# A change to a kernel

A Trainium2 kernel in raw Bass. Each change is traced through the code before it is run; then its result is given, and at the end why.

## The inputs

From the reference program:

~~~python
kernel_name = 'mk_hybrid_d1_jaxref_r4_6f4303'
~~~

The reference program's inputs, by name, type and shape:

~~~text
L0_attn_a_x: float32 [2, 2048, 256]
L0_attn_a_Wk: float32 [256, 256]
L0_attn_a_Wv: float32 [256, 256]
L0_attn_a_Wq: float32 [256, 256]
L0_attn_a_Wout: float32 [256, 256]
L0_attn_a_W0: float32 [256, 256]
L0_attn_a_W1: float32 [256, 256]
L0_attn_a_Wg_decay: float32 [1, 256]
L0_attn_a_bg_decay: float32 [1]
L0_attn_a_Wg_lr: float32 [1, 256]
L0_attn_a_bg_lr: float32 [1]
L0_attn_a_Wg_mom: float32 [1, 256]
L0_attn_a_bg_mom: float32 [1]
L0_attn_b_W_dq: float32 [256, 64]
L0_attn_b_W_uq: float32 [64, 256]
L0_attn_b_W_dkv: float32 [256, 64]
L0_attn_b_W_uk: float32 [64, 256]
L0_attn_b_W_uv: float32 [64, 256]
L0_attn_b_W_o: float32 [256, 256]
L0_ffn_gamma: float32 [256]
L0_ffn_beta: float32 [256]
L0_ffn_w_q: float32 [2048, 256]
L0_ffn_keys: float32 [8, 64, 2, 128]
L0_ffn_key_in: float32 [4096, 256]
L0_ffn_key_out: float32 [4096, 256]
~~~

## The kernel

This version passes the check below. Parts that the changes do not touch are left out, as marked.

~~~python
from contextlib import ExitStack
import concourse.bass as bass
from concourse import mybir
F32, F16, BF16 = mybir.dt.float32, mybir.dt.float16, mybir.dt.bfloat16
U16 = mybir.dt.uint16
ALU, ACT, AX = mybir.AluOpType, mybir.ActivationFunctionType, mybir.AxisListType
P = 128
D = 256
DH = D // P
BATCH, SEQ = 2, 2048
T = BATCH * SEQ
BLK = 512
BT = BLK // P
NBLK = T // BLK
CH = 256
NCH = T // CH
LN_EPS = 1e-5
ONE = 1
class Chain:
    def __init__(self, eng, sem, base=0):
        self.eng, self.sem, self.base, self.n = eng, sem, base, 0
# ... lines 22 to 24 left out
    def wait(self):
        self.eng.wait_ge(self.sem, ONE + self.base + self.n)
# ... lines 27 to 35 left out
NY, AHEAD = 3, 3
# ... lines 37 to 42 left out
NX = NE // P
PS, PAIR = 16, 2
NS = P // PS
NG = NX // 2
HR, WR = 2, 2
# ... lines 48 to 50 left out
class FeatureNorm:
    LEAD = 5
    def __init__(self, nc, sem, ctx, tag, xt_dram, ident):
        def sb(name, shape, dt=F32):
            return ctx.enter_context(nc.sbuf_tensor(tag + "ln_" + name, shape, dt))
        self.nc, self.xt_dram, self.ident = nc, xt_dram, ident
        self.y = [sb(f"y{i}", [P, BT, D]) for i in range(NY)]
        self.xln, self.xt = ([sb(f"{n}{u}", [P, BT, D]) for u in range(2)] for n in ("xln", "xt"))
        self.xt = [x[:].rearrange("p t d -> p (t d)").rearrange("p (h b) -> p h b", h=DH) for x in self.xt]
        self.stats, self.mv = ([sb(f"{n}{u}", [P, BT, w]) for u in range(2)] for n, w in (("stats", 6), ("mv", 2)))
        self.var_eps, self.rstd = ([sb(f"{n}{u}", [P, BT]) for u in range(2)] for n in ("var_eps", "rstd"))
        self.tmp, self.gate = sb("tmp", [P, BT]), sb("gate", [P, 1])
        self.bn_st = sb("bn_st", [P, DH, NBLK, 6])
        self.pxt = [ctx.enter_context(nc.psum_tensor(f"{tag}ln_pxt{u}", [P, DH, BLK], F32)) for u in range(2)]
        self.y_ready, self.steps = sem(tag + "ln_y_ready"), sem(tag + "ln_steps")
        self.y_stored = [sem(f"{tag}ln_y_stored{i}") for i in range(NY)]
        self.xt_stored = [sem(f"{tag}ln_xt_stored{u}") for u in range(2)]
        self.var_ready, self.root_ready = sem(tag + "ln_var_ready"), sem(tag + "ln_root_ready")
        self.xln_ready, self.xt_ready = sem(tag + "ln_xln_ready"), sem(tag + "ln_xt_ready")
        self.xt_copied, self.counted = sem(tag + "ln_xt_copied"), sem(tag + "ln_counted")
    def rows_of(self, c):
        return self.y[c // 2 % NY][:, c % 2 * 2:c % 2 * 2 + 2, :]
    def wait_rows_free(self, dve, c):
        m = c // 2
        if c % 2 == 0 and m >= NY:
            dve.wait_ge(self.y_stored[m % NY], ONE + m // NY * 32)
            dve.wait_ge(self.xln_ready, ONE + m - NY + 1)
    def store_rows(self, sp, c, y_rows):
        sp.wait_ge(self.y_ready, ONE + c + 1)
        sp.dma_start(y_rows[:, c * 2:c * 2 + 2, :], self.rows_of(c)).then_inc(self.y_stored[c // 2 % NY], 16)
    def statistics(self, dve, chain, m):
        nc, u = self.nc, m % 2
        dve.wait_ge(self.y_ready, ONE + 2 * m + 2)
        if m >= 2:
            dve.wait_ge(self.xln_ready, ONE + m - 1)
# ... lines 86 to 93 left out
    def normalise(self, dve, chain, m):
# ... lines 95 to 102 left out
        last.then_inc(self.xln_ready, 1)
# ... lines 104 to 115 left out
    def tensor_step(self, pe, c):
        m = (c - 3) // 2
        if c % 2 and 0 <= m < NBLK:
            pe.wait_ge(self.xln_ready, ONE + m + 1)
# ... lines 120 to 126 left out
    def scalar_step(self, act, c):
# ... lines 128 to 132 left out
        if c % 2 == 0 and 0 <= m < NBLK:
            act.wait_ge(self.xt_ready, ONE + m + 1)
            if m >= 2:
                act.wait_ge(self.xt_stored[m % 2], ONE + m // 2 * 16 * (BLK // CH))
                act.wait_ge(self.counted, ONE + m - 1)
            self.nc.scalar.copy(self.xt[m % 2], self.pxt[m % 2][:]).then_inc(self.xt_copied, 1)
    def sync_step(self, sp, c):
        m = (c - 5) // 2
        if c % 2 and 0 <= m < NBLK:
            sp.wait_ge(self.xt_copied, ONE + m + 1)
            for k in range(BLK // CH):
                sp.dma_start(self.xt_dram[m * (BLK // CH) + k, :, :, :],
                             self.xt[m % 2][:, :, k * CH:(k + 1) * CH]).then_inc(self.xt_stored[m % 2], 16)
        self.load_ahead(sp, c)
    def wait_stored(self, sp):
        for u in range(2):
            sp.wait_ge(self.xt_stored[u], ONE + 16 * NBLK // 2 * (BLK // CH))
        for i in range(NY):
            sp.wait_ge(self.y_stored[i], ONE + 32 * len(range(i, NBLK, NY)))
def product_key_memory(nc, sem, tag, stage, x_dram, y_dram, xt_dram, ident, weights, gamma, beta):
    with ExitStack() as ctx:
        def sb(name, shape, dt=F32):
            return ctx.enter_context(nc.sbuf_tensor(tag + name, shape, dt))
        wct, kin_t, kout = weights
        scale = sb("scale", [P, DH])
        shift = sb("shift", [P, DH])
        hidden = [sb(f"hidden{i}", [P, NX, CH]) for i in range(2)]
        xt_in = sb("xt_in", [P, DH, CH])
        xt_loaded = sem(tag + "xt2_loaded")
        with ExitStack() as first:
            def fb(name, shape, dt=F32):
                return first.enter_context(nc.sbuf_tensor(tag + name, shape, dt))
            norm = FeatureNorm(nc, sem, first, tag, xt_dram, ident)
            bn_mv, bn_var = fb("bn_mv", [P, DH, 2]), fb("bn_var", [P, DH])
            bn_tmp, gb = fb("bn_tmp", [P, DH]), fb("gb", [P, 2, DH])
            gb_loaded, bn_steps = sem(tag + "gb_loaded"), sem(tag + "bn_steps")
            bn_var_ready, bn_root_ready = sem(tag + "bn_var_ready"), sem(tag + "bn_root_ready")
            def load_ahead(sp, c):
                if c == 1:
                    with nc.allow_non_contiguous_dma(reason="512 scalars"):
                        sp.dma_start(gb[:, 0, :], gamma.rearrange("(h p) -> p h", p=P)).then_inc(gb_loaded, 16)
                        sp.dma_start(gb[:, 1, :], beta.rearrange("(h p) -> p h", p=P)).then_inc(gb_loaded, 16)
                if c == XT_IN_AT:
                    sp.wait_ge(norm.xt_stored[0], ONE + 16 * (BLK // CH))
                    sp.dma_start(xt_in[:], xt_dram[0, :, :, :]).then_inc(xt_loaded, 16)
            def feature_root(act):
                act.wait_ge(bn_var_ready, ONE + 1)
                nc.scalar.activation(scale[:], bn_var[:], ACT.Sqrt).then_inc(bn_root_ready, 1)
            def feature_scales(dve):
                chain = Chain(dve, bn_steps)
                dve.wait_ge(norm.counted, ONE + NBLK)
                for dh in range(DH):
                    chain.mark(nc.vector.bn_aggr(bn_mv[:, dh, :], norm.bn_st[:, dh, :, :].rearrange("p b s -> p (b s)")))
                chain.wait()
                nc.vector.tensor_scalar_add(bn_var[:], bn_mv[:, :, 1], BN_EPS).then_inc(bn_var_ready, 1)
                dve.wait_ge(bn_root_ready, ONE + 1)
                chain.link(newton_reciprocal(nc, chain, scale[:], scale[:], bn_var[:], bn_tmp))
                dve.wait_ge(gb_loaded, ONE + 32)
                chain.link(nc.vector.tensor_tensor(scale[:], scale[:], gb[:, 0, :], ALU.mult))
                chain.link(nc.vector.tensor_tensor(bn_tmp[:], bn_mv[:, :, 0], scale[:], ALU.mult))
                chain.link(nc.vector.tensor_tensor(shift[:], gb[:, 1, :], bn_tmp[:], ALU.subtract))
            norm.load_ahead, norm.feature_root, norm.feature_scales = load_ahead, feature_root, feature_scales
            stage(norm)
        routed_experts(nc, sem, tag, x_dram, y_dram, xt_dram, ident, xt_in, wct, kin_t, kout, scale, shift,
                       xt_loaded, hidden)
def routed_experts(nc, sem, tag, x_dram, y_dram, xt_dram, ident, xt_in, wct, kin_t, kout, scale, shift, xt_loaded,
                   hidden):
    with ExitStack() as ctx:
        def sb(name, shape, dt=F32):
            return ctx.enter_context(nc.sbuf_tensor(tag + name, shape, dt))
        def pb(name, shape):
            return ctx.enter_context(nc.psum_tensor(tag + name, shape, F32))
        parts = [h[:].rearrange("p x t -> p (x t)").bitcast(F16).rearrange("p (x t k) -> p x t k", x=NX, k=2) for h in hidden]
        xt = [sb(f"xtc{b}", [P, 2, DH, CH], F16) for b in range(2)]
# ... lines 207 to 231 left out
        ring = [sb(f"weighted{i}", [P, NX * 2 * PS]) for i in range(WR)]
# ... lines 233 to 238 left out
        p_out = pb("p_out", [P, 2, D])
# ... lines 240 to 250 left out
        x_loaded, y_ready, y_stored = sem(tag + "xres_loaded"), sem(tag + "y_ready"), sem(tag + "y_stored")
# ... lines 252 to 254 left out
        def above(eng, s, value):
            if not isinstance(value, int) or value > 0:
                eng.wait_ge(s, ONE + value)
# ... lines 258 to 267 left out
        def _(pool):
# ... lines 269 to 272 left out
            def split_xt(c, slot):
                pool.wait_ge(xt_copied, ONE + c + 1)
                nc.gpsimd.tensor_tensor(xt[slot][:, 1, :, :], xt_in[:], xt[slot][:, 0, :, :], ALU.subtract).then_inc(xt_lo_ready, 1)
# ... lines 276 to 292 left out
        def _(sp):
            def load_xt(c):
                above(sp, xt_lo_ready, c)
                sp.dma_start(xt_in[:], xt_dram[bass.ds(c, 1), :, :, :].rearrange("c p h t -> (c p) h t")).then_inc(xt_loaded, 16)
            def load_x(c):
                above(sp, y_stored, c * 16)
                sp.dma_start(xres[:], x_view[:, bass.ds(c * 2, 2), :]).then_inc(x_loaded, 16)
            def store_y(c):
                sp.wait_ge(y_ready, ONE + c + 1)
# ... lines 302 to 400 left out
        def _(act):
            def normalise(c):
                act.wait_ge(xt_loaded, ONE + c * 16 + 16)
# ... lines 404 to 408 left out
            def copy_xt(c, slot):
                above(act, hid_ready, (c - 1) * NG)
                nc.scalar.copy(xt[slot][:, 0, :, :], xt_in[:]).then_inc(xt_copied, 1)
# ... lines 412 to 471 left out
        def _(dve):
# ... lines 473 to 570 left out
            def add_residual(c):
                dve.wait_ge(out_read, ONE + (c + 1) * NG)
                dve.wait_ge(x_loaded, ONE + c * 16 + 16)
                nc.vector.scalar_tensor_tensor(xres[:].rearrange("p u d -> p (u d)"), p_out[:].rearrange("p u d -> p (u d)"),
                                               1.0 / E_SCALE ** 2, xres[:].rearrange("p u d -> p (u d)"), ALU.mult, ALU.add).then_inc(y_ready, 1)
# ... lines 576 to 623 left out
            one_hots(0, 0, 0)
            one_hots(0, 0, 1)
            first_maxima(1, 1)
            assert chain.n == PICK_STEPS
            rounds(dve, one)
            add_residual(NCH - 1)
# ... lines 630 to 636 stand in the diff
    with ExitStack() as ctx:
        def sb(name, shape, dt=F32):
            return ctx.enter_context(nc.sbuf_tensor("mg_" + name, shape, dt))
        def ring(name, shape, n, dt=F32):
# ... lines 641 to 647 stand in the diff
        sig, a1, dsilu, err, d1, tmp = (ring(n, [P, D], WORK) for n in ("sig", "a1", "dsilu", "err", "d1", "tmp"))
        a1t, errt = ring("a1t", [P, DH, P], WORK), ring("errt", [P, DH, P], WORK)
        p_pre, p_a1t, p_err, p_errt, p_back = pb("pre"), pb("a1t"), pb("err"), pb("errt"), pb("back")
        p_grad1, p_grad0t = pb("grad1"), pb("grad0t")
        names = ("var_ready", "root_ready", "xln_ready", "x_turned", "xt_copied", "counted", "ln_steps", "pre_ready", "sig_ready", "a1_ready", "dsilu_ready", "a1t_turned", "a1t_ready",
                 "err_summed", "err_ready", "errt_turned", "errt_ready", "back_ready", "d1_ready", "grads_added")
        s = {n: sem("mg_" + n) for n in names}
        x_loaded, xt_stored = ([sem(f"mg_{n}{i}") for i in range(k)] for n, k in (("x_loaded", RX), ("xt_stored", RT)))
# ... lines 656 to 658 left out
        XG, SLOTS = 4, 4
        wq, keyrows = sb("wq", [P, 2 * NH, D]), sb("keyrows", [P, NH, KD])
        keys_t = sb("keys_t", [P, NH, NK, 2])
        kin, kout = ring("kin", [P, XG, D], SLOTS), ring("kout", [P, XG, D], SLOTS)
# ... lines 663 to 666 left out
        natural = {"W0": kin[0][:, 0:DH, :], "Wk": w["Wk"], "Wv": kin[0][:, DH:2 * DH, :], "W1": w["W1"], "Wout": kin[1][:, 0:DH, :]}
        turned = (("W0", "W0T", p_err, 1.0), ("Wk", "WkT", p_a1t, 1.0), ("Wv", "minusWvT", p_pre, -1.0), ("W1", "W1T", p_grad1, 1.0),
                  ("Wout", "WoutT", p_grad0t, 1.0))
        NGATE = 3
        wg, weighted, bias = sb("wg", [P, NGATE, DH]), sb("weighted", [P, NGATE, DH]), sb("bias", [P, NGATE])
        mean, gates = sb("mean", [P, DH, 2]), sb("gates", [P, NGATE])
        minus_lr, keep = sb("minus_lr", [P, 1]), sb("keep", [P, 1])
# ... lines 674 to 680 stand in the diff
        N_KEYT, N_WCT, N_KIN, N_KOUT = NH // 4, 4, DH * NX // XG, NX // XG
        FIRST_KIN = N_KEYT + N_WCT
        N_PREP, KOUT_AT = FIRST_KIN + N_KIN, 3
        assert N_PREP <= NT and (N_KOUT - 1) * KOUT_AT + 1 < NT
        block = ctx.enter_context(nc.Block())
        def above(eng, what, value):
            if value > 0:
                eng.wait_ge(what, ONE + value)
        def valid(n):
            return 0 <= n < NT
        def pipeline(step):
            for n in range(-LEAD, NT + 3):
# ... lines 693 to 699 left out
        def kout_item(n):
            return n // KOUT_AT if n % KOUT_AT == 0 and n // KOUT_AT < N_KOUT else None
        def kout_home(j, a):
            return kout_t[:, a, j * XG:(j + 1) * XG, :]
        @block.sync
        def _(sp):
# ... lines 706 to 712 stand in the diff
            def load_kin(j):
                above(sp, prep_taken, FIRST_KIN + DH * (j - SLOTS + 1) if j >= SLOTS else 0)
                sp.dma_start(kin[j % SLOTS][:], key_in.rearrange("(x y) d -> y x d", y=P)[:, j * XG:(j + 1) * XG, :]).then_inc(
                    kin_loaded[j % SLOTS], 16)
            def load_kout(j):
                above(sp, kout_lo, j - SLOTS + 1)
                sp.dma_start(kout[j % SLOTS][:], key_out.rearrange("(x y) d -> y x d", y=P)[:, j * XG:(j + 1) * XG, :]).then_inc(
                    kout_loaded[j % SLOTS], 16)
            for c in range(RX):
                load_x(c)
            for name in parameters:
                sp.dma_start(natural[name][:], parameters[name].rearrange("(h p) d -> p h d", p=P)).then_inc(w_loaded, 16)
            sp.dma_start(keyrows[:], keys.rearrange("h k s d -> (k s) h d")).then_inc(keys_loaded, 16)
            sp.dma_start(wq[:], w_q.rearrange("(b k) d -> k b d", k=P)).then_inc(keys_loaded, 16)
# ... lines 727 to 731 left out
            for n in range(-LEAD, NT + 3):
                if n % 2 == 0:
                    if RX <= n // 2 + 1 + RX < NCH:
                        load_x(n // 2 + 1 + RX)
# ... lines 736 to 744 left out
                if n == GATES_AT - 2:
                    sp.wait_ge(kout_lo, ONE + N_KOUT)
                    sp.dma_start(wq_rows, Wq.rearrange("(h p) d -> p h d", p=P)).then_inc(us["loaded"], 16)
                    with nc.allow_non_contiguous_dma(reason="768 scalars"):
                        for g in range(NGATE):
                            sp.dma_start(wg[:, g, :], gate_w[g].rearrange("o (h p) -> p (o h)", p=P)).then_inc(us["loaded"], 16)
                    sp.wait_ge(us["bias_zero"], ONE + 1)
                    for g in range(NGATE):
# ... lines 753 to 758 stand in the diff
            pool.wait_ge(ident_zero, ONE + 1)
            nc.gpsimd.affine_select(out=ident[:], in_=ident[:], compare_op=ALU.not_equal, fill=1.0, base=0,
                                    pattern=[[-1, P]], channel_multiplier=1).then_inc(ident_ready, 1)
        @block.tensor
        def _(pe):
            def turn_parameters():
                pe.wait_ge(ident_ready, ONE + 1)
                pe.wait_ge(w_loaded, ONE + 16 * len(turned))
                for name, _, bank, _ in turned:
                    for a in range(DH):
                        for b in range(DH):
                            last = nc.tensor.transpose(bank[:, b * D + a * P:b * D + (a + 1) * P],
                                                       natural[name][:, a, b * P:(b + 1) * P], ident[:])
                    last.then_inc(w_turned, 1)
                pe.wait_ge(w_copied, ONE + 1)
                for h in range(DH):
                    for m in range(DH):
                        last = nc.tensor.matmul(p_errt[:, h * D:(h + 1) * D], w["Wk"][:, m, h * P:(h + 1) * P], w["W0T"][:, m, :],
                                                start=m == 0, stop=m == DH - 1)
                last.then_inc(w_product, 1)
            def prepare(n):
                above(pe, prep_taken, n)
                if n < N_KEYT:
                    if n == 0:
                        pe.wait_ge(keys_loaded, ONE + 32)
                    for j in range(4):
                        last = nc.tensor.transpose(p_prep[:, j * P:(j + 1) * P], keyrows[:, 4 * n + j, :], ident[:])
# ... lines 786 to 790 left out
                else:
# ... lines 792 to 794 left out
                    for x in range(XG):
                        last = nc.tensor.transpose(p_prep[:, x * P:(x + 1) * P], kin[j % SLOTS][:, x, dh * P:(dh + 1) * P], ident[:])
                last.then_inc(prep_ready, 1)
            def tile(t):
                return xt[t // 2 % RT][:, :, t % 2 * P:t % 2 * P + P]
            def turn_rows(t):
                c = t // 2
                pe.wait_ge(s["xln_ready"], ONE + c + 1)
                above(pe, s["d1_ready"], t - 3)
                above(pe, s["xt_copied"], t)
                for h in range(DH):
                    last = nc.tensor.transpose(turned_rows[:, h * P:(h + 1) * P], xln[c % RL][:, t % 2, h * P:(h + 1) * P], ident[:])
                last.then_inc(s["x_turned"], 1)
            def step(n):
                m1, m2, m3 = (n - 1) % WORK, (n - 2) % WORK, (n - 3) % WORK
                if valid(n - 1):
                    pe.wait_ge(s["a1_ready"], ONE + n)
                    above(pe, s["a1t_ready"], n - 1)
                    for h in range(DH):
                        last = nc.tensor.transpose(p_a1t[:, h * P:(h + 1) * P], a1[m1][:, h * P:(h + 1) * P], ident[:])
                    last.then_inc(s["a1t_turned"], 1)
                if valid(n - 2):
                    pe.wait_ge(s["err_ready"], ONE + n - 1)
                    above(pe, s["errt_ready"], n - 2)
                    for h in range(DH):
                        last = nc.tensor.transpose(p_errt[:, h * P:(h + 1) * P], err[m2][:, h * P:(h + 1) * P], ident[:])
# ... lines 821 to 835 left out
                        last = nc.tensor.matmul(p_back[:, 0:D], errt[m2][:, h, :], w["W1"][:, h, :], start=h == 0, stop=h == DH - 1)
# ... lines 837 to 845 left out
                if valid(n - 3):
# ... lines 847 to 854 left out
                    last.then_inc(s["grads_added"], 1)
# ... lines 856 to 861 left out
            def sum_gates():
                pe.wait_ge(us["bias_loaded"], ONE + 16 * NGATE)
                pe.wait_ge(us["gate_in"], ONE + 1)
# ... lines 865 to 867 left out
                last.then_inc(us["gate_sum"], 1)
# ... lines 869 to 876 left out
            pe.wait_ge(us["grad0t_ready"], ONE + 1)
            products(p_g0, w["WkT"], grad0t).then_inc(us["g0_ready"], 1)
# ... lines 879 to 881 left out
            pe.wait_ge(us["loaded"], ONE + 16 * (NGATE + 1))
            products(p_first, wq_rows, w0n).then_inc(us["first_ready"], 1)
        @block.scalar
        def _(act):
# ... lines 886 to 897 left out
            def copy_tile(t):
                c = t // 2
                act.wait_ge(s["x_turned"], ONE + t + 1)
                if c >= RT:
                    act.wait_ge(s["err_summed"], ONE + 2 * (c - RT) + 2)
                    act.wait_ge(s["counted"], ONE + c - RT + 1)
                    act.wait_ge(xt_stored[c % RT], ONE + c // RT * 16)
# ... lines 905 to 915 left out
            def step(n):
# ... lines 917 to 936 left out
                if n == GATES_AT + 2:
                    act.wait_ge(us["gate_sum"], ONE + 1)
                    nc.scalar.activation(gates[:], p_gate, ACT.Sigmoid).then_inc(us["gate_ready"], 1)
            pipeline(step)
            act.wait_ge(s["grads_added"], ONE + NT)
            nc.scalar.copy(grad0t[:].rearrange("p h e -> p (h e)"), p_grad0t[:]).then_inc(us["grad0t_ready"], 1)
# ... lines 943 to 947 left out
        def _(dve):
# ... lines 949 to 957 left out
            def statistics(c):
                u = c % 2
                dve.wait_ge(x_loaded[c % RX], ONE + (c // RX + 1) * 16)
# ... lines 961 to 969 left out
            def normalise(c):
# ... lines 971 to 974 left out
                for t in range(2):
                    last = nc.vector.tensor_scalar(xln[c % RL][:, t, :], x[c % RX][:, t, :], mv[u][:, t, 0:1], rstd[u][:, t:t + 1],
                                                   ALU.subtract, ALU.mult)
                last.then_inc(s["xln_ready"], 1)
            def count(c):
                dve.wait_ge(s["xt_copied"], ONE + 2 * c + 2)
                for h in range(DH):
                    last = nc.vector.bn_stats(feature_stats[:, h, c, :], xt[c % RT][:, h, :])
# ... lines 983 to 987 left out
            def step(n):
                m, m1, m2 = n % WORK, (n - 1) % WORK, (n - 2) % WORK
                if valid(n):
                    dve.wait_ge(s["sig_ready"], ONE + n + 1)
                    above(dve, s["grads_added"], n - WORK + 1)
# ... lines 993 to 1020 left out
            def gate_sums():
                chain.mark(nc.vector.memset(ones, 1.0))
                chain.mark(nc.vector.memset(zero, 0.0))
                for h in range(DH):
                    chain.mark(nc.vector.bn_aggr(mean[:, h, :], feature_stats[:, h, :, :].rearrange("p b s -> p (b s)")))
                dve.wait_ge(us["loaded"], ONE + 16 * (NGATE + 1))
                chain.wait()
                nc.vector.tensor_tensor(weighted[:], wg[:], mean[:, :, 0].unsqueeze(1).to_broadcast([P, NGATE, DH]),
                                        ALU.mult).then_inc(us["gate_in"], 1)
            def take_gates():
                dve.wait_ge(us["gate_ready"], ONE + 1)
                chain.mark(nc.vector.tensor_scalar(keep[:], gates[:, 0:1], -1.0, 1.0, ALU.mult, ALU.add))
                chain.mark(nc.vector.tensor_scalar_mul(minus_lr[:], gates[:, 1:2], -ERR_SCALE))
                chain.mark(nc.vector.tensor_scalar(mom, zero, gates[:, 2:3], None, ALU.mult))
            def step_layer(grad, g, old, new, done):
                limit = GRAD_CLIP / ERR_SCALE
                chain.link(nc.vector.tensor_scalar(g, grad, -limit, limit, ALU.max, ALU.min))
                chain.link(nc.vector.scalar_tensor_tensor(g, g, minus_lr[:], flat(mom), ALU.mult, ALU.add))
                nc.vector.scalar_tensor_tensor(new, old, keep[:], g, ALU.mult, ALU.add).then_inc(done, 1)
            chain = Chain(dve, s["ln_steps"])
            nc.vector.memset(bias[:], 0.0).then_inc(us["bias_zero"], 1)
            pipeline(step)
            dve.wait_ge(s["grads_added"], ONE + NT)
# ... lines 1044 to 1062 stand in the diff
                eng.wait_ge(what, ONE + value)
        @block.sync
# ... lines 1065 to 1073 stand in the diff
                if c < NCH:
                    norm.store_rows(sp, c, out_rows)
                norm.sync_step(sp, c)
            norm.wait_stored(sp)
        @block.tensor
        def _(pe):
            def pre(c):
                u = c % 2
                pe.wait_ge(xt_loaded[c % AHEAD], ONE + (c // AHEAD + 1) * 16)
                above(pe, hid_ready, c - 1)
                for eh in range(DH):
                    for h in range(DH):
                        last = nc.tensor.matmul(p_pre[u][:, eh, :], first_w[:, h, eh * P:(eh + 1) * P], xt[c % AHEAD][:, h, :],
                                                start=h == 0, stop=h == DH - 1)
                last.then_inc(pre_ready, 1)
            def out(c):
                u = c % 2
                pe.wait_ge(hid_ready, ONE + c + 1)
                above(pe, norm.y_ready, c - 1)
                for t in range(2):
                    for eh in range(DH):
                        last = nc.tensor.matmul(p_out[u][:, t, :], hid[u][:, eh, t * P:(t + 1) * P], second_w[:, eh, :],
# ... lines 1096 to 1098 left out
            for c in range(NCH + norm.LEAD - 1):
                if c + 1 < NCH:
                    pre(c + 1)
                if c < NCH:
                    out(c)
                norm.tensor_step(pe, c)
        @block.scalar
# ... lines 1106 to 1118 stand in the diff
                    sigmoid(c + 1)
                norm.scalar_step(act, c)
                if c + 2 < NCH:
                    load_x(c + 2)
            norm.feature_root(act)
        @block.vector
        def _(dve):
            def hidden(c):
                dve.wait_ge(sig_ready, ONE + c + 1)
                above(dve, out_ready, c - 1)
                nc.vector.tensor_tensor(hid[c % 2][:], p_pre[c % 2][:], sig[c % 2][:], ALU.mult).then_inc(hid_ready, 1)
            def residual(c):
# ... lines 1131 to 1137 stand in the diff
                if c + 1 < NCH:
                    hidden(c + 1)
                if c < NCH:
# ... lines 1141 to 1154 stand in the diff
NU = BATCH * AH // HG
GD = HG * DK
QT, QB, STEP = SEQ // P, SEQ // BLK, BLK // P
PAIRS = ((0, 0), (0, 1), (1, 0), (0, 2), (2, 0), (1, 1))
KS_ROWS = len(PAIRS) * DK
M_ROWS = 3
# ... lines 1161 to 1168 left out
def attention_project(nc, sem, x_dram, qk_dram, v_dram, ident, W_dq, W_dkv, W_uq, W_uk, W_uv):
    with ExitStack() as ctx:
        def sb(name, shape, dt=F32):
            return ctx.enter_context(nc.sbuf_tensor("ap_" + name, shape, dt))
        def pair(name, shape, dt=F32):
            return [sb(f"{name}{u}", shape, dt) for u in range(2)]
        def pb(name, shape):
            return ctx.enter_context(nc.psum_tensor("ap_" + name, shape, F32))
        XIN = 3
        down, up = sb("down", [P, DH, 2 * DC]), {n: sb("up_" + n, [P, D]) for n in "qkv"}
        xin, xln = [sb(f"xin{i}", [P, BT, D]) for i in range(XIN)], pair("xln", [P, BT, D])
        ln_stats, mv, gate = pair("ln_stats", [P, BT, 6]), pair("mv", [P, BT, 2]), sb("gate", [P, 1])
        var_eps, rstd, ln_tmp = pair("var_eps", [P, BT]), pair("rstd", [P, BT]), sb("ln_tmp", [P, BT])
        xt, ct = pair("xt", [P, DH, CH]), pair("ct", [P, CH])
        parts = {n: pair("parts_" + n, [P, 3, DH, CH], BF16) for n in "qk"}
        rest = {n: pair("rest_" + n, [P, DH, CH]) for n in "qk"}
        v = pair("v", [P, AH // HG, 2, HG, VC])
        p_xt, p_v = pb("p_xt", [P, DH, CH]), pb("p_v", [P, DH, CH])
        p_c = [pb(f"p_c{u}", [P, 512]) for u in range(2)]
        p_up = {n: [pb(f"p_{n}{u}", [P, DH, CH]) for u in range(2)] for n in "qk"}
        up_zero, weights, v_ones = sem("ap_up_zero"), sem("ap_weights"), sem("ap_v_ones")
        s = {n: sem("ap_" + n) for n in (
            "var_ready", "root_ready", "xln_ready", "xt_ready", "xt_copied", "c_ready", "c_copied", "q_ready", "k_ready",
            "v_ready", "first_q", "first_k", "rest_q", "rest_k", "second_q", "second_k", "third_q", "third_k", "v_copied",
            "ln_steps")}
        x_loaded, stored = [sem(f"ap_x_loaded{i}") for i in range(XIN)], [sem(f"ap_stored{u}") for u in range(2)]
# ... lines 1195 to 1197 left out
        rows = x_dram.rearrange("(n p) d -> p n d", p=P)
        block = ctx.enter_context(nc.Block())
        def above(eng, what, value):
            if value > 0:
                eng.wait_ge(what, ONE + value)
        @block.sync
        def _(sp):
            def load(m):
                above(sp, s["xln_ready"], m - XIN + 1)
                sp.dma_start(xin[m % XIN][:], rows[:, m * BT:(m + 1) * BT, :]).then_inc(x_loaded[m % XIN], 16)
            load(0)
            for i, w in enumerate((W_dq, W_dkv)):
                sp.dma_start(down[:, :, i * DC:(i + 1) * DC], w.rearrange("(h p) c -> p h c", p=P)).then_inc(weights, 16)
            load(1)
            sp.wait_ge(up_zero, ONE + 3)
            sp.dma_start(up["q"][0:DC, :], W_uq).then_inc(weights, 16)
            sp.dma_start(up["k"][DC:P, :], W_uk).then_inc(weights, 16)
            sp.dma_start(up["v"][DC:P, :], W_uv).then_inc(weights, 16)
# ... lines 1216 to 1236 left out
        def _(pe):
            def transpose(n):
                pe.wait_ge(s["xln_ready"], ONE + n // 2 + 1)
# ... lines 1240 to 1252 left out
            pe.wait_ge(weights, ONE + 80)
# ... lines 1254 to 1272 left out
        def _(act):
# ... lines 1274 to 1276 left out
            def copy_xt(n):
                act.wait_ge(s["xt_ready"], ONE + n + 1)
                above(act, s["c_ready"], n - 1)
                nc.scalar.copy(xt[n % 2][:], p_xt[:]).then_inc(s["xt_copied"], 1)
            def copy_compressed(n):
                act.wait_ge(s["c_ready"], ONE + n + 1)
                above(act, s["v_ready"], n - 1)
                nc.scalar.copy(ct[n % 2][:], p_c[n % 2][:, 0:CH]).then_inc(s["c_copied"], 1)
# ... lines 1285 to 1310 left out
        def _(dve):
            chain = Chain(dve, s["ln_steps"])
            def statistics(m):
                dve.wait_ge(x_loaded[m % XIN], ONE + (m // XIN + 1) * 16)
# ... lines 1315 to 1323 left out
            def normalise(m):
# ... lines 1325 to 1330 left out
                last.then_inc(s["xln_ready"], 1)
# ... lines 1332 to 1354 left out
def attention_plan():
# ... lines 1356 to 1371 left out
    AHEAD = 2
# ... lines 1373 to 1397 left out
def attention_units(nc, sem, out_t, qk_dram, v_dram, ao_dram, ident):
    steps, turns, starts, ends, prologue = attention_plan()
    NST, SLOTS, ROWS = len(steps), 3, HG * STEP
    with ExitStack() as ctx:
        def sb(name, shape, dt=F32):
            return ctx.enter_context(nc.sbuf_tensor("at_" + name, shape, dt))
        def pb(name, shape):
            return ctx.enter_context(nc.psum_tensor("at_" + name, shape, F32))
# ... lines 1406 to 1423 left out
        loaded = [sem(f"at_loaded{i}") for i in range(SLOTS)]
# ... lines 1425 to 1429 left out
        def above(eng, what, value):
            if value > 0:
                eng.wait_ge(what, ONE + value)
        def unit_loaded(eng, n):
            eng.wait_ge(loaded[n % SLOTS], ONE + (n // SLOTS + (n % SLOTS != 0)) * 16 * N_LOADS)
        @block.gpsimd
        def _(pool):
# ... lines 1437 to 1443 left out
            for i in range(SLOTS):
# ... lines 1445 to 1449 left out
                last.then_inc(s["ones_set"], 1)
        @block.sync
        def _(sp):
# ... lines 1453 to 1456 left out
            def load(n, i):
                slot = n % SLOTS
                if i < N_LOADS - 1:
# ... lines 1460 to 1462 left out
                    sp.dma_start(tile[slot][r * DK:(r + 1) * DK, :, :], src).then_inc(loaded[slot], 16)
                else:
                    sp.dma_start(v[slot][:].rearrange("p t h c -> p (t h c)"), v_dram[n, :, :]).then_inc(loaded[slot], 16)
            def rows(b):
# ... lines 1467 to 1505 left out
        def _(pe):
# ... lines 1507 to 1519 left out
            def turn_maxima(b):
# ... lines 1521 to 1523 left out
                nc.tensor.transpose(p_ring[number % RING][:, 0:P], row_max[:], ident[:]).then_inc(s["turn_ready"], 1)
# ... lines 1525 to 1574 left out
            pe.wait_ge(s["ones_set"], ONE + SLOTS)
# ... lines 1576 to 1590 left out
        def _(act):
# ... lines 1592 to 1602 left out
            for g in range(NST):
                n, qb, kt = steps[g]
                off = P * max(0, kt - STEP * qb)
                for pair in range(2):
                    act.wait_ge(s["s_ready"], ONE + 2 * g + pair + 1)
# ... lines 1608 to 1614 left out
        def _(dve):
# ... lines 1616 to 1667 left out
            nc.vector.tensor_copy(identb[:], ident[:]).then_inc(s["made"], 1)
# ... lines 1669 to 1678 left out
def attention_output(nc, sem, norm, x_dram, y_dram, ao_dram, W_o):
    with ExitStack() as ctx:
        def pair(name, shape):
            return [ctx.enter_context(nc.sbuf_tensor(f"ao_{name}{u}", shape, F32)) for u in range(2)]
        wo = ctx.enter_context(nc.sbuf_tensor("ao_wo", [P, DH, D], F32))
        rows = [ctx.enter_context(nc.sbuf_tensor(f"ao_rows{i}", [P, 2, D], F32)) for i in range(AHEAD)]
# ... lines 1685 to 1688 left out
        rows_loaded, x_loaded = ([sem(f"ao_{n}{u}") for u in range(k)] for n, k in (("rows_loaded", AHEAD), ("x_loaded", 2)))
        ain, xin, yout = (d.rearrange("(n p) d -> p n d", p=P) for d in (ao_dram, x_dram, y_dram))
        block = ctx.enter_context(nc.Block())
        def above(eng, what, value):
            if value > 0:
                eng.wait_ge(what, ONE + value)
        @block.sync
        def _(sp):
            def load_rows(c):
                above(sp, turned, c - AHEAD + 1)
                sp.dma_start(rows[c % AHEAD][:], ain[:, c * 2:c * 2 + 2, :]).then_inc(rows_loaded[c % AHEAD], 16)
# ... lines 1700 to 1702 left out
            for c in range(NCH + norm.LEAD - 1):
                if c + AHEAD < NCH:
                    load_rows(c + AHEAD)
# ... lines 1706 to 1710 left out
        def _(pe):
            def turn(c):
                u = c % 2
                pe.wait_ge(rows_loaded[c % AHEAD], ONE + (c // AHEAD + 1) * 16)
                above(pe, copied, c - 1)
                for h in range(DH):
                    for t in range(2):
                        last = nc.tensor.transpose(p_t[u][:, h, t * P:(t + 1) * P], rows[c % AHEAD][:, t, h * P:(h + 1) * P], norm.ident[:])
                last.then_inc(turned, 1)
            def product(c):
                u = c % 2
                pe.wait_ge(copied, ONE + c + 1)
                above(pe, norm.y_ready, c - 1)
# ... lines 1724 to 1737 left out
        def _(act):
            def load_x(c):
                above(act, norm.y_ready, c - 1)
                act.dma_start(x[c % 2][:], xin[:, c * 2:c * 2 + 2, :]).then_inc(x_loaded[c % 2], 16)
# ... lines 1742 to 1745 left out
            load_x(0)
            load_x(1)
            copy_rows(0)
            for c in range(NCH + norm.LEAD - 1):
# ... lines 1750 to 1752 left out
                if c + 2 < NCH:
                    load_x(c + 2)
            norm.feature_root(act)
        @block.vector
        def _(dve):
            chain = Chain(dve, norm.steps)
            for c in range(NCH + norm.LEAD - 1):
                if c < NCH:
                    dve.wait_ge(summed, ONE + c + 1)
                    dve.wait_ge(x_loaded[c % 2], ONE + (c // 2 + 1) * 16)
                    norm.wait_rows_free(dve, c)
                    nc.vector.tensor_tensor(norm.rows_of(c), p_y[c % 2][:], x[c % 2][:], ALU.add).then_inc(norm.y_ready, 1)
                norm.vector_step(dve, chain, c)
            norm.feature_scales(dve)
def attention(nc, sem, out_t, x_dram, qk_dram, v_dram, ao_dram, ident, W_dq, W_uq, W_dkv, W_uk, W_uv):
    attention_project(nc, sem, x_dram, qk_dram, v_dram, ident, W_dq, W_dkv, W_uq, W_uk, W_uv)
    attention_units(nc, sem, out_t, qk_dram, v_dram, ao_dram, ident)
LATER_OF_EXPERTS = """
iota_ready xn_ready xt2_copied sim_ready sim_copied sim_used best_ready exp_ready picks_ready picks_turned
picks_copied p_lo_ready hot_ready hot_steps route_ready routed hid_ready gelu_ready xt_lo_ready out_read
hi_ready lo_ready xres_loaded y_ready y_stored steps base_ready maxima_ready
""".split()
LATER_OF_ATTENTION = """
at_made at_mask_zero at_turn_ready at_turn_taken at_row_max_ready at_m_steps at_m_ready
at_m_loaded at_s_ready at_prob_ready at_pv_done at_out_copied at_ao_steps at_ao_ready at_ones_set
at_floor_set at_p_o_zero at_row_zero at_loaded0 at_loaded1 at_loaded2 at_v_loaded at_first_loaded0
at_first_loaded1 at_first_loaded2 at_first_loaded3 at_stored0 at_stored1
""".split()
class StageSemaphores:
    def __init__(self, nc, later=()):
        self.nc, self.sems, self.later = nc, [], {}
        for name in later:
            self.later[name] = self.nc.alloc_semaphore(name=name)
            self.sems.append(self.later[name])
            self.nc.gpsimd.sem_inc(self.later[name], ONE)
    def __enter__(self):
        return self.sem
    def sem(self, name):
        if name in self.later:
            return self.later[name]
        self.sems.append(self.nc.alloc_semaphore(name=name))
        self.nc.sync.sem_inc(self.sems[-1], ONE)
        return self.sems[-1]
    def __exit__(self, kind, value, trace):
        if kind is None:
            self.nc.all_engine_barrier()
            self.nc.clear_and_free_semaphores(self.sems)
            self.nc.all_engine_barrier()
def hybrid_block(nc, a, out):
# ... lines 1802 to 1805 left out
    x1, x2, x3 = (scratch(n, (T, D)) for n in ("x1", "x2", "x3"))
    xt0, xt = (scratch(n, (NCH, P, DH, CH)) for n in ("xt0", "xt"))
# ... lines 1808 to 1810 left out
    def m(name):
        return a["L0_attn_a_" + name]
    def b(name):
        return a["L0_attn_b_" + name]
    def f(name):
        return a["L0_ffn_" + name]
    with ExitStack() as ctx:
        first_w, second_w = (ctx.enter_context(nc.sbuf_tensor(n, [P, DH, D], F32)) for n in ("first_w", "second_w"))
# ... lines 1819 to 1830 stand in the diff
        with StageSemaphores(nc, ["f2_" + name for name in LATER_OF_EXPERTS]) as sem:
            product_key_memory(nc, sem, "f2_", lambda norm: attention_output(nc, sem, norm, x2, x3, ao, b("W_o")),
                               x3, y, xt, ident, weights, f("gamma"), f("beta"))
def kernel(**inputs):
    import numpy as _np
    import concourse.bacc as _bacc
# ... lines 1837 to 1848 left out
~~~

## The check

Each version is built for the chip and then run in the instruction-level simulator with its race detector on. The run must end, and the outputs must be finite and agree with the reference within bounds. A version can fail by a data race, a semaphore race, a deadlock, NaN or inf, wrong values, a read of memory that it has not written, or a refusal by the build. The simulator fills memory that was never written with NaN and refuses most reads of bytes that still belong to an earlier tile. The race detector takes semaphore waits and drains, with what follows from them, as order. Queue order serves between TensorE's matmuls and transposes, except in the row-tile case below; on another engine it does not order a compute instruction's write after an earlier compute instruction's read, whatever the distance. It also counts as data races, when nothing orders them, two engines on one PSUM bank and 32-partition quadrant, reads included; two matmuls from different row tiles of one tiling mode into one bank and quadrant; and two Pool instructions in which different Q7 cores both read or both write the same 16 partitions, the cores being counted from each operand's start partition. A wait on an engine's compute instruction covers its earlier compute instructions. Most reads of SBUF or PSUM bytes last written under another tensor's name are refused, padding included.

## Change 1, to the kernel above

~~~diff
--- before.py
+++ after.py
@@ -630,7 +630,7 @@
 ERR_CLIP, GRAD_CLIP = 5.0, 1.0
 ERR_SCALE = 2.0 / 1024.0
 NT = T // P
-def memory_gradients(nc, sem, x_dram, xt_dram, ident, parameters, w, grad0t, feature_stats, experts, gate_w,
+def memory_gradients(nc, sem, read, x_dram, xt_dram, ident, parameters, w, grad0t, feature_stats, experts, gate_w,
                      gate_b, Wq, first_w, second_w):
     WORK, RX, RL, RT, LEAD, LAG = 4, 3, 4, 3, 4, 8
     w_q, keys, key_in, key_out, wct, kin_t, kout_t = experts
@@ -641,7 +641,7 @@
             return [sb(f"{name}{i}", shape, dt) for i in range(n)]
         def pb(name):
             return ctx.enter_context(nc.psum_tensor("mg_" + name, [P, DH * P * 2], F32))
-        x, xln, xt = ring("x", [P, 2, D], RX), ring("xln", [P, 2, D], RL), ring("xt", [P, DH, CH], RT)
+        x, xln, xt = read.row_slots[0:RX], read.row_slots[RX:] + ring("xln", [P, 2, D], RL - 2), ring("xt", [P, DH, CH], RT)
         stats, mv = ring("stats", [P, 2, 6], 2), ring("mv", [P, 2, 2], 2)
         var_eps, rstd = ring("var_eps", [P, 2], 2), ring("rstd", [P, 2], 2)
         ln_tmp, gate = sb("ln_tmp", [P, 2]), sb("gate", [P, 1])
@@ -674,7 +674,7 @@
         g0, g1, w0n, w1n, zero, mom = (kin[i // 2][:, i % 2 * DH:(i % 2 + 1) * DH, :] for i in range(6))
         ones, wq_rows = kin[3][:, 0, 0:P], kout[0][:, 0:DH, :]
         p_gate, p_g0, p_second, p_first = p_prep[:, 0:NGATE], p_pre, p_a1t, p_errt
-        u_names = ("loaded", "ones_set", "bias_zero", "bias_loaded", "gate_in", "gate_sum", "gate_ready", "grad0t_ready", "g0_ready",
+        u_names = ("loaded", "bias_zero", "bias_loaded", "gate_in", "gate_sum", "gate_ready", "grad0t_ready", "g0_ready",
                    "w0n_ready", "w1n_ready", "first_ready", "second_ready")
         us = {n: sem("mu_" + n) for n in u_names}
         GATES_AT = NT - 1
@@ -706,7 +706,7 @@
             rows = x_dram.rearrange("(n p) d -> p n d", p=P)
             def load_x(c):
                 above(sp, s["xln_ready"], c - RX + 1)
-                sp.dma_start(x[c % RX][:], rows[:, c * 2:c * 2 + 2, :]).then_inc(x_loaded[c % RX], 16)
+                sp.dma_start(x[c % RX], rows[:, c * 2:c * 2 + 2, :]).then_inc(x_loaded[c % RX], 16)
             def store_xt(c):
                 sp.wait_ge(s["xt_copied"], ONE + 2 * c + 2)
                 sp.dma_start(xt_dram[c, :, :, :], xt[c % RT][:]).then_inc(xt_stored[c % RT], 16)
@@ -753,6 +753,12 @@
                         sp.dma_start(bias[0:1, g:g + 1], gate_b[g].rearrange("(o n) -> o n", o=1)).then_inc(us["bias_loaded"], 16)
             for b in range(RT):
                 sp.wait_ge(xt_stored[b], ONE + 16 * len(range(b, NCH, RT)))
+            sp.wait_ge(s["xln_ready"], ONE + NCH)
+            for c in range(AHEAD):
+                read.load_xt(sp, c)
+            sp.wait_ge(s["grads_added"], ONE + NT - 4)
+            for c in range(2):
+                read.load_x(sp, c)
         @block.gpsimd
         def _(pool):
             nc.gpsimd.memset(ident[:], 0.0).then_inc(ident_zero, 1)
@@ -1044,19 +1050,28 @@
             step_layer(p_grad1[:], flat(g1), flat(w["W1"]), flat(w1n), us["w1n_ready"])
             dve.wait_ge(us["g0_ready"], ONE + 1)
             step_layer(p_g0[:], flat(g0), flat(w["W0T"]), flat(w0n), us["w0n_ready"])
-def memory_read(nc, sem, norm, x_dram, y_dram, xt_dram, first_w, second_w):
+class ReadInput:
+    def __init__(self, nc, sem, row_slots, x_dram, xt_dram):
+        self.row_slots = [row_slots[:, 2 * i:2 * i + 2, :] for i in range(AHEAD + 2)]
+        self.xt = [r.rearrange("p a d -> p (a d)").rearrange("p (h t) -> p h t", h=DH) for r in self.row_slots[0:AHEAD]]
+        self.x = self.row_slots[AHEAD:]
+        self.xt_loaded, self.x_loaded = ([sem(f"mr_{n}{i}") for i in range(k)] for n, k in (("xt_loaded", AHEAD), ("x_loaded", 2)))
+        self.rows, self.xt_dram = x_dram.rearrange("(n p) d -> p n d", p=P), xt_dram
+    def load_xt(self, eng, c):
+        eng.dma_start(self.xt[c % AHEAD], self.xt_dram[c, :, :, :]).then_inc(self.xt_loaded[c % AHEAD], 16)
+    def load_x(self, eng, c):
+        eng.dma_start(self.x[c % 2], self.rows[:, c * 2:c * 2 + 2, :]).then_inc(self.x_loaded[c % 2], 16)
+def memory_read(nc, sem, norm, read, y_dram, first_w, second_w):
     with ExitStack() as ctx:
         def pair(name, shape):
             return [ctx.enter_context(nc.sbuf_tensor(f"mr_{name}{u}", shape, F32)) for u in range(2)]
-        xt = [ctx.enter_context(nc.sbuf_tensor(f"mr_xt{i}", [P, DH, CH], F32)) for i in range(AHEAD)]
+        xt, x, xt_loaded, x_loaded = read.xt, read.x, read.xt_loaded, read.x_loaded
         sig, hid = pair("sig", [P, DH, CH]), pair("hid", [P, DH, CH])
-        x = pair("x", [P, 2, D])
         p_pre = [ctx.enter_context(nc.psum_tensor(f"mr_p_pre{u}", [P, DH, CH], F32)) for u in range(2)]
         p_out = [ctx.enter_context(nc.psum_tensor(f"mr_p_out{u}", [P, 2, D], F32)) for u in range(2)]
         pre_ready, sig_ready, hid_ready, out_ready = (
             sem("mr_" + n) for n in ("pre_ready", "sig_ready", "hid_ready", "out_ready"))
-        xt_loaded, x_loaded = ([sem(f"mr_{n}{u}") for u in range(k)] for n, k in (("xt_loaded", AHEAD), ("x_loaded", 2)))
-        rows, out_rows = (d.rearrange("(n p) d -> p n d", p=P) for d in (x_dram, y_dram))
+        out_rows = y_dram.rearrange("(n p) d -> p n d", p=P)
         block = ctx.enter_context(nc.Block())
         def above(eng, what, value):
             if value > 0:
@@ -1065,9 +1080,7 @@
         def _(sp):
             def load_xt(c):
                 above(sp, pre_ready, c - AHEAD + 1)
-                sp.dma_start(xt[c % AHEAD][:], xt_dram[c, :, :, :]).then_inc(xt_loaded[c % AHEAD], 16)
-            for c in range(AHEAD):
-                load_xt(c)
+                read.load_xt(sp, c)
             for c in range(NCH + norm.LEAD - 1):
                 if c + AHEAD < NCH:
                     load_xt(c + AHEAD)
@@ -1106,13 +1119,11 @@
         def _(act):
             def load_x(c):
                 above(act, norm.y_ready, c - 1)
-                act.dma_start(x[c % 2][:], rows[:, c * 2:c * 2 + 2, :]).then_inc(x_loaded[c % 2], 16)
+                read.load_x(act, c)
             def sigmoid(c):
                 act.wait_ge(pre_ready, ONE + c + 1)
                 above(act, hid_ready, c - 1)
                 nc.scalar.activation(sig[c % 2][:], p_pre[c % 2][:], ACT.Sigmoid).then_inc(sig_ready, 1)
-            load_x(0)
-            load_x(1)
             sigmoid(0)
             for c in range(NCH + norm.LEAD - 1):
                 if c + 1 < NCH:
@@ -1131,7 +1142,7 @@
                 dve.wait_ge(out_ready, ONE + c + 1)
                 dve.wait_ge(x_loaded[c % 2], ONE + (c // 2 + 1) * 16)
                 norm.wait_rows_free(dve, c)
-                nc.vector.tensor_tensor(norm.rows_of(c), p_out[c % 2][:], x[c % 2][:], ALU.add).then_inc(norm.y_ready, 1)
+                nc.vector.tensor_tensor(norm.rows_of(c), p_out[c % 2][:], x[c % 2], ALU.add).then_inc(norm.y_ready, 1)
             chain = Chain(dve, norm.steps)
             hidden(0)
             for c in range(NCH + norm.LEAD - 1):
@@ -1141,14 +1152,14 @@
                     residual(c)
                 norm.vector_step(dve, chain, c)
             norm.feature_scales(dve)
-def neural_memory(nc, sem, x_dram, xt_dram, ident, Wk, Wv, Wq, Wout, W0, W1, gate_w, gate_b, experts, first_w, second_w):
+def neural_memory(nc, sem, read, x_dram, xt_dram, ident, Wk, Wv, Wq, Wout, W0, W1, gate_w, gate_b, experts, first_w, second_w):
     with ExitStack() as ctx:
         def sb(name, shape=(P, DH, D)):
             return ctx.enter_context(nc.sbuf_tensor("nm_" + name, list(shape), F32))
         w = {n: sb(n) for n in ("Wk", "W1", "W0T", "WkT", "minusWvT", "W1T", "WoutT", "W0WkT")}
         grad0t = sb("grad0t")
         feature_stats = sb("feature_stats", (P, DH, NCH, 6))
-        memory_gradients(nc, sem, x_dram, xt_dram, ident, {"W0": W0, "Wk": Wk, "Wv": Wv, "W1": W1, "Wout": Wout}, w,
+        memory_gradients(nc, sem, read, x_dram, xt_dram, ident, {"W0": W0, "Wk": Wk, "Wv": Wv, "W1": W1, "Wout": Wout}, w,
                          grad0t, feature_stats, experts, gate_w, gate_b, Wq, first_w, second_w)
 AH, DK, DC = 16, 16, 64
 HG = 4
@@ -1819,12 +1830,14 @@
         ident = ctx.enter_context(nc.sbuf_tensor("ident", [P, P], F32))
         weights = [ctx.enter_context(nc.sbuf_tensor(n, shape, dt)) for n, shape, dt in (
             ("wct_in", [P, DH, NSUB], F32), ("kin_in", [P, 2, DH, NE], F16), ("kout_in", [P, 2, NX, D], F16))]
-        with StageSemaphores(nc) as sem:
-            neural_memory(nc, sem, x, xt0, ident, m("Wk"), m("Wv"), m("Wq"), m("Wout"), m("W0"), m("W1"),
-                          [m("Wg_decay"), m("Wg_lr"), m("Wg_mom")], [m("bg_decay"), m("bg_lr"), m("bg_mom")],
-                          (f("w_q"), f("keys"), f("key_in"), f("key_out"), *weights), first_w, second_w)
-        with StageSemaphores(nc, ["f1_" + name for name in LATER_OF_EXPERTS]) as sem:
-            product_key_memory(nc, sem, "f1_", lambda norm: memory_read(nc, sem, norm, x, x1, xt0, first_w, second_w),
+        with ExitStack() as shared, StageSemaphores(nc, ["f1_" + name for name in LATER_OF_EXPERTS]) as f1_sem:
+            row_slots = shared.enter_context(nc.sbuf_tensor("row_slots", [P, 2 * (AHEAD + 2), D], F32))
+            read = ReadInput(nc, f1_sem, row_slots, x, xt0)
+            with StageSemaphores(nc) as sem:
+                neural_memory(nc, sem, read, x, xt0, ident, m("Wk"), m("Wv"), m("Wq"), m("Wout"), m("W0"), m("W1"),
+                              [m("Wg_decay"), m("Wg_lr"), m("Wg_mom")], [m("bg_decay"), m("bg_lr"), m("bg_mom")],
+                              (f("w_q"), f("keys"), f("key_in"), f("key_out"), *weights), first_w, second_w)
+            product_key_memory(nc, f1_sem, "f1_", lambda norm: memory_read(nc, f1_sem, norm, read, x1, first_w, second_w),
                                x1, x2, xt, ident, weights, f("gamma"), f("beta"))
         with StageSemaphores(nc, LATER_OF_ATTENTION) as sem:
             attention(nc, sem, second_w[:].rearrange("p h d -> p (h d)"), x2, qk, v, ao, ident, b("W_dq"), b("W_uq"), b("W_dkv"), b("W_uk"), b("W_uv"))
~~~

### Trace

1. The diff, in order.
- `memory_gradients` takes `read`. Its `x` ring becomes `read.row_slots[0:RX]`; `xln` becomes the remaining slots plus `ring("xln", ..., RL - 2)`.
- `"ones_set"` leaves `u_names`.
- `load_x` drops a `[:]`.
- SP gains, after the `xt_stored` waits: a wait on `xln_ready`, three `read.load_xt`, a wait on `grads_added`, two `read.load_x`.
- New `ReadInput`: five slots, two views, semaphores `mr_xt_loaded0..2` and `mr_x_loaded0..1`.
- `memory_read` takes `xt`, `x`, `xt_loaded` and `x_loaded` from `read` and loses its first three `load_xt` and first two `load_x`.
- `neural_memory` passes `read` on.
- `hybrid_block` opens the f1 semaphore stage and `row_slots` around both stages, with the memory stage's own semaphores nested inside.

2. Slots. `AHEAD` is 3, so `row_slots` is [P, 10, 256] F32, five slots of 2 KiB. With RX = 3, `x` gets slots 0, 1, 2. `read.row_slots[RX:]` has two entries (3, 4) and the ring adds two tensors, so `xln` has four and `c % RL` stays in range. The read stage sees `xt` = slots 0..2 and `x` = slots 3, 4. The view `"p a d -> p (a d)"` merges a contiguous 512 elements, then splits into h = 2, t = 256, which matches the `[P, DH, CH]` block of `xt_dram[c]`. Printed uses index with three subscripts, and an access pattern takes those like a tensor does.

3. Are slots 0..2 free when `read.load_xt` writes them? SP first does `sp.wait_ge(s["xln_ready"], ONE + NCH)`, NCH = 16, so 17. `normalise(c)` gives one increment, on its last instruction, so 17 means `normalise(15)` finished. For c = 0 the reads of slot 0 are long past; chunks 13, 14, 15 sit in slots 1, 2, 0 and are the last readers. The `statistics` reads precede on the same engine, and a wait on an engine's compute instruction covers its earlier compute instructions. The row loads themselves were awaited by `dve.wait_ge(x_loaded[c % RX], ...)` before those reads. Both directions are closed by the 17.

4. Is the DRAM content there? `read.load_xt` reads xt0 chunks 0, 1, 2. The Trainium skill's DMA page says two DMAs through one queue are not ordered, so a completion wait is needed. The loop `sp.wait_ge(xt_stored[b], ONE + 16 * len(range(b, NCH, RT)))` stands ahead: 6, 5, 5 stores, values 97, 81, 81. These are full totals, so every store has landed. Ordered.

5. Slots 3 and 4 were `xln[0]` and `xln[1]`, holding chunks 0, 4, 8, 12 and 1, 5, 9, 13. Chunks 14 and 15 go to the ring tensors. The last tiles in the shared slots are 24..27. SP waits `grads_added` at ONE + NT - 4 = 29, i.e. 28 increments, tiles 0..27. The increment for tile t is at `valid(n - 3)`, one per tile. `turn_rows(27)` feeds tile 27's gradients, so its transpose is earlier on PE and covered. Would 27 have been short by one? Tile 27 is the 28th, and 28 is asked for. The last DVE writes, chunks 12 and 13, are awaited through `xln_ready` 17 as well. The gradient's operand lines 847-854 are left out, but if they read `xln` that same increment covers them.

6. Can SP hang on the new waits? They stand after all loads and stores that SP issues in the loop, including those awaited by the gates through `us["loaded"]` and `us["bias_loaded"]`. `normalise` depends on row loads already issued; `grads_added` 28 on PE work whose inputs are issued. No other engine waits for the new loads inside this block, so no cycle arises.

7. Semaphores across the stage boundary. `read` calls `f1_sem`; those names are not in `later`, so SP adds ONE before it issues the DMAs. The inner `__exit__` clears only its own `self.sems`, so increments still in flight on `mr_*` are untouched. The five are cleared at the f1 exit, after all were awaited by PE or DVE. Values: `pre(0)` waits slot 0 at 17; `pre(3)` at 33, where `load_xt(3)` is issued after `pre_ready` 2, i.e. after `pre(0)` consumed 17. For rows, `residual(0)` waits 17; ACT's `load_x(2)` waits `y_ready` 2, after `residual(0)` read the slot. Two issuers, SP then ACT, share one semaphore, but never in flight together.

8. Was a wait lost with the removed lines? The old `load_xt` calls for c = 0..2 had `above(sp, pre_ready, c - 2)`, values -2, -1, 0, no wait. Old `load_x(0)` and `load_x(1)` likewise. ACT's loop still begins loading at c + 2 = 2, and SP's at c + 3 = 3: all 16 chunks are loaded once.

9. `"ones_set"`: the printed memset of `ones` is `chain.mark(nc.vector.memset(ones, 1.0))`, followed by `chain.wait()` before `gate_in`; PE waits `gate_in`. The printed code has no use of `us["ones_set"]`; lines 865-867 are left out, and no printed increment would serve such a wait.

10. Semaphore count. The f1 stage adds 28 later names and 5 loads while the memory stage holds 20 + 6 + 12 and more in left-out lines. That is below the 256 on the core that the Trainium skill's overview gives, of which some are reserved.

11. Space. `memory_gradients`: minus 6 KiB for `x`, minus 4 KiB for `xln`, plus 10 KiB shared: zero. f1's first part: minus 6 and minus 4, plus 10: zero. But `row_slots` lives on through `routed_experts` of f1, 10 KiB more than before. From the constants, `j >= SLOTS` and keyrows of P rows suggest NX = 32: two `hidden` of 32 KiB, `kin_in` and `kout_in` 32 KiB each, then `xt_in`, `xtc`, `weighted`, `xres` and the stage weights, about 157 KiB. Lines 207-231 are left out, so the total against about 208 KiB cannot be formed. This remains a risk, not a finding.

12. Names and lifetimes. Every byte of slots 0..4 is written and read under `row_slots`, and DMA rewrites each wholly before the read stage reads it. The context exits in the order f1 semaphores (barrier), then `row_slots`, so release is safe.

13. Weighing. No certain fault appears. The riskiest access is the preload into slots 3 and 4 while PE still works on tiles 28..31, closed by `sp.wait_ge(s["grads_added"], ONE + NT - 4)`. The remaining doubt is the 10 KiB carried into the expert stage, which would end in a build refusal. The forecast is a pass.

Verdict before the run: it passes the check (chance of passing: 82 in 100).

### Result

The version failed with a semaphore race.

~~~text
SemaphoreRace: Activation (I-3222) waits for semaphore $151 mr_pre_ready >= 2, which can be met by PE (I-2957) (incremented it to 1), PE (I-2962) (incremented it to 2) and also by PE (I-2957) (incremented it to 1), SP (I-2853) (incremented it to 3): on hardware the wait may pass after either.
~~~

## Trying a fix

The message says that Activation's wait `mr_pre_ready >= 2`, in `sigmoid(0)`, can be met by PE's two increments without SP's initial ONE. `memory_read` allocates this semaphore, so SP's `sem_inc` follows the memory stage's closing barriers. Formerly SP issued the first `load_xt` after it, and `pre(0)` waited for that load. The preloads moved into `memory_gradients` satisfy `xt_loaded` beforehand, so `pre(0)` and `pre(1)` may both precede SP's increment. The other three `mr_` semaphores and `FeatureNorm`'s are exposed alike. A repair must order every late initial increment before another engine's first increment of that semaphore, or put the increments that a wait does not count after that wait or after the increments counted. One `all_engine_barrier` after the allocations covers them all and keeps the preloads; extending the list of `later` names would need each name.

~~~diff
--- before.py
+++ after.py
@@ -1073,4 +1073,5 @@
             sem("mr_" + n) for n in ("pre_ready", "sig_ready", "hid_ready", "out_ready"))
         out_rows = y_dram.rearrange("(n p) d -> p n d", p=P)
+        nc.all_engine_barrier()
         block = ctx.enter_context(nc.Block())
         def above(eng, what, value):
~~~

SP reaches the barrier only after its initial increments, and PE, Activation and DVE start the read block after it, so a wait for 2 needs just one PE increment beyond the ONE. The norm's semaphores are covered as well. The barrier adds no tensor and waits for no preload, so space and progress stay as they were. The remaining risk is a second fault hidden behind the first, likely in the shared slots or the carried 10 KiB. Chance of passing: 86 in 100.

The patched version passed the check.

The run confirms the cause: with `nc.all_engine_barrier()` the version passes, though it was not run on a chip. The patch removes the reported race by real order and keeps the preloads, giving up only engines starting before the barrier. "`FeatureNorm`'s are exposed alike" is too wide, and so is "every late initial increment": `y_stored` and `xt_stored` rise further only by SP's own DMAs, issued after its initial increments. By the printed waits the norm's other semaphores are not exposed either: other engines raise them only after `out(0)`, whose wait needs SP's ONE on `hid_ready` or, through `hidden(1)`, on `sig_ready`, and SP issues both after the norm's.

## Why change 1 failed

The rule comes from the message: a wait must not be meetable by different sets of increments. An increment that a wait did not count is safe if it is ordered after the wait or after the increments counted; SP's late ONE was ordered after neither. Before the change, `pre(0)`'s wait for a load that SP issued after its ONE gave the order.

On a chip the code shows no early pass: a missing ONE only delays a wait, any two increments include `pre(0)`, and SP's increment waits for nothing in the read stage. This race alone looks like the checker's objection only; not run.

The trace in hindsight. Step 8 asked "Was a wait lost with the removed lines?" and looked only at the `above` thresholds and at which chunks are loaded. The removed `for c in range(AHEAD): load_xt(c)` carried an order itself.

Step 7 says that "SP adds ONE before it issues the DMAs". That holds for the five semaphores made in `ReadInput`, but was not tested for `sem("mr_" + n)` in `memory_read`, nor for the names of `FeatureNorm`. `StageSemaphores.sem` issues a bare `self.nc.sync.sem_inc`, and of that class's methods only `__exit__` has barriers. Asking what puts that increment before PE's first `then_inc(pre_ready, 1)` would have shown that nothing remains.

The slot, store and gradient counts of steps 2 to 6 hold on recount. Step 11's space doubt did not materialise: the failing version was built and simulated, and the patched version, which passes, keeps `row_slots`. Step 13, which names that space as "The remaining doubt", left out the order of the initial increments.

To carry over. When first loads move ahead of a stage boundary, check each semaphore still created after it: what orders its initial increment before another engine's first increment, or puts the increments that a wait does not count after that wait, now that the load which followed it on the same queue is gone.
